# A change to a kernel

A Trainium2 kernel in raw Bass. Each change is traced through the code before it is run; then its result is given, and at the end why.

## The inputs

From the reference program:

~~~python
kernel_name = 'mk_conv_preact_d2_conv_nchw128_r4_6f4025'
_drawn_inputs = setup_inputs
def setup_inputs(seed: int=0):
    np.random.seed(seed)
    _w = jnp.asarray
    def _rec_inputs():
        import jax
        import jax.numpy as jnp
        _gk = jax.random.key(seed)
        x = -7.109e-05 + 0.9999 * jax.random.normal(jax.random.fold_in(_gk, 1), (8, 32, 64, 64), jnp.float32)
        return x
    x = _rec_inputs()
    def _L0_conv_setup():
        import jax, jax.numpy as jnp
        import numpy as np
        B, CIN, COUT, NH, M1, M2, H, W = (8, 32, 32, 1, 32, 32, 64, 64)
        HC = COUT // NH
        key = jax.random.key(seed)
        k1, k2, k3 = jax.random.split(key, 3)
        x = jax.random.normal(k1, (B, CIN, H, W), jnp.float32)
        scales = jnp.asarray(0.01 * 2.0 ** np.arange(NH), jnp.float32)
        weight = jax.random.normal(k2, (NH, HC, HC, M1, M2), jnp.float32) * scales[:, None, None, None, None]
        fc_w = jax.random.normal(k3, (COUT, CIN), jnp.float32) * np.float32(np.sqrt(2.0 / (CIN + COUT)))
        fc_b = jnp.zeros((COUT,), jnp.float32)
        return {'x': x, 'weight': weight, 'fc_w': fc_w, 'fc_b': fc_b}
    _L0_conv_all = _L0_conv_setup()
    _L0_conv_in = {k: v for k, v in _L0_conv_all.items() if k in ('weight', 'fc_w', 'fc_b')}
    del _L0_conv_all
    def _L1_conv_setup():
        import jax, jax.numpy as jnp
        from jax import lax
        import numpy as np
        B, CIN, COUT, H, W = (16, 32, 32, 32, 32)
        K_NUM, KH, KW = (16, 3, 3)
        key = jax.random.key(seed)
        k1, k2, k3 = jax.random.split(key, 3)
        x = jax.random.normal(k1, (B, CIN, H, W), dtype=jnp.float32)
        dft_weight = jax.random.normal(k2, (K_NUM, COUT, CIN, KH, KW, 2), dtype=jnp.float32) * 0.1
        ksm_w = jax.random.normal(k3, (K_NUM, CIN), dtype=jnp.float32) * 0.05
        bias = jnp.zeros((COUT,), dtype=jnp.float32)
        fbm_scale = jnp.ones((1, COUT, 1, 1), dtype=jnp.float32)
        return {'x': x, 'dft_weight': dft_weight, 'ksm_w': ksm_w, 'bias': bias, 'fbm_scale': fbm_scale}
    _L1_conv_all = _L1_conv_setup()
    _L1_conv_in = {k: v for k, v in _L1_conv_all.items() if k in ('dft_weight', 'ksm_w', 'bias', 'fbm_scale')}
    del _L1_conv_all
    return {'x': x, 'L0_conv_weight': _L0_conv_in['weight'], 'L0_conv_fc_w': _L0_conv_in['fc_w'], 'L0_conv_fc_b': _L0_conv_in['fc_b'], 'L1_conv_dft_weight': _L1_conv_in['dft_weight'], 'L1_conv_ksm_w': _L1_conv_in['ksm_w'], 'L1_conv_bias': _L1_conv_in['bias'], 'L1_conv_fbm_scale': _L1_conv_in['fbm_scale']}
def setup_inputs(seed=0):
    import zlib
    import numpy as np
    out = dict(_drawn_inputs(seed))
    spreads = {'L0_conv_fc_b': (0.0, 0.1), 'L1_conv_bias': (0.0, 0.1), 'L1_conv_fbm_scale': (1.0, 0.2)}
    factors = {}
    for name, (base, spread) in spreads.items():
        noise = np.random.default_rng([zlib.crc32(name.encode()), seed]).standard_normal(out[name].shape)
        drawn = base * np.exp(spread * noise) if base else spread * noise
        out[name] = jnp.asarray(drawn.astype(out[name].dtype))
    for name, factor in factors.items():
        out[name] = (out[name] * factor).astype(out[name].dtype)
    return out
~~~

## The kernel

This version passes the check below. Parts that the changes do not touch are left out, as marked.

~~~python
from contextlib import ExitStack
import numpy as np
import concourse.bass as bass
from concourse import mybir
F32 = mybir.dt.float32
ALU = mybir.AluOpType
ACT = mybir.ActivationFunctionType
AX_X = mybir.AxisListType.X
B, C, H, W = 8, 32, 64, 64
M1 = 32
NPIX = H * W
EPS = 1e-5
K_NUM = 16
CLIP = 10.0
SLOTS = 3
# ... lines 16 to 28 stand in the diff
NPARAM = P_SCALE_ROW + 32
def constants():
    th = 2 * np.pi / H
    m = np.arange(M1)
    h = np.arange(H)
    out = np.zeros((128, NCONST), np.float64)
    def put(name, a):
        k = 128 * CONSTS.index(name)
        out[:, k:k + 128] = a.reshape(128, 128)
    a = np.zeros((2, H, 2, 2, 8, 4))
    for p in range(2):
        for mg in range(4):
            t = th * np.outer(h, 8 * mg + np.arange(8))
            a[p, :, 0, p, :, mg] = np.cos(t)
            a[p, :, 1, p, :, mg] = -np.sin(t)
    put("fwd_h", a)
    t = th * np.outer(h, m)
    a = np.zeros((2, W, 2, 2, M1))
    a[0, :, 0, 0], a[0, :, 0, 1] = np.cos(t), -np.sin(t)
    a[1, :, 0, 0], a[1, :, 0, 1] = np.sin(t), np.cos(t)
    put("fwd_w", a)
    for name, (fr, fi) in (("inv_re", (np.cos, lambda t: -np.sin(t))), ("inv_im", (np.sin, np.cos))):
        a = np.zeros((2, 8, 4, 2, 2, H))
        for x in range(2):
            for ml in range(8):
                for mg in range(4):
                    t = th * (8 * mg + ml) * h
                    a[x, ml, mg, 0, x] = fr(t)
                    a[x, ml, mg, 1, x] = fi(t)
        put(name, a)
    a = np.zeros((2, 2, M1, 2, W))
    weight = np.where(m == 0, 1.0, 2.0)[:, None] / NPIX
    for y in range(2):
        a[0, y, :, y] = weight * np.cos(th * np.outer(m, h))
        a[1, y, :, y] = -weight * np.sin(th * np.outer(m, h))
    put("inv_w", a)
    put("mean_c", np.tile(np.eye(32), (4, 4)) / NPIX)
    put("eye", np.tile(np.eye(32), (4, 4)))
    a = np.zeros((128, 4, 32))
    for k in range(K_NUM):
        a[k, k % 4] = 1
        out[k, MASKK + k // 4] = 1
# ... lines 71 to 79 stand in the diff
    with ExitStack() as ctx:
        def sb(name, n):
            return ctx.enter_context(nc.sbuf_tensor(name, [128, n], F32))
        def sem(name):
            return ctx.enter_context(nc.semaphore(name))
        cst = sb("cst", NCONST)
        prm = sb("prm", NPARAM)
        x_buf = sb("x_buf", 4 * C * W)
        t_buf = sb("t_buf", 8192)
        y_buf = sb("y_buf", B * UB * WP)
        w_buf = sb("w_buf", B * (UB + 1) * WP)
        bd_buf = sb("bd_buf", 4096)
        q_buf = sb("q_buf", 4096)
        sq_trash, att_diag = q_buf[:, 0:2048], q_buf[:, 2048:2560]
        r_buf = sb("r_buf", 4096)
        taps = sb("taps", 4 * TAP_N)
# ... lines 96 to 103 stand in the diff
        def const(name):
# ... lines 105 to 124 stand in the diff
            return xh[:, k // 2, 8 * (k % 2):8 * (k % 2) + 8]
        def x_squares(k):
            at = 1024 * (k % 2)
            return q_buf[:, at:at + 1024].rearrange("p (c q w) -> p c q w", q=2, w=W)
        mixed = q_buf[:].rearrange("p (nl b ml g) -> p nl b ml g", nl=8, b=B, ml=8)
        r_modes = r_buf[:].rearrange("p (g o y n) -> p g o y n", g=2, y=2, o=32)
# ... lines 131 to 137 stand in the diff
        g2 = {k: st2[:, 48 + 8 * i:56 + 8 * i].rearrange("p (g b) -> p g b", g=2) for i, k in enumerate(names)}
        rd1, rsum = st2[:, 136:137], st2[:, 137:138]
        soft = sb("soft", 2 * 32)
        scale_row = prm[:, P_SCALE_ROW:P_SCALE_ROW + 32]
        scale_in = sb("scale_in", 32)
# ... lines 143 to 151 stand in the diff
        xb_in = [sem(f"xb_in{b}") for b in range(B)]
        stored = [sem(f"stored{k}") for k in range(2)]
        f1_done = sem("f1_done"); stat_done = sem("stat_done"); f2_done = sem("f2_done")
        mix_done = sem("mix_done"); fc_done = sem("fc_done"); i1_done = sem("i1_done")
        i2_done = sem("i2_done"); sum_done = sem("sum_done"); logits_done = sem("logits_done")
        spread_done = sem("spread_done"); agg_done = sem("agg_done")
        conv_done = sem("conv_done"); bias_done = sem("bias_done")
        sq_ready = sem("sq_ready"); y_act = sem("y_act"); std_ready = sem("std_ready")
        mixed_ready = sem("mixed_ready"); r_act = sem("r_act"); t_act = sem("t_act")
        sq2_ready = sem("sq2_ready"); std2_ready = sem("std2_ready"); exp_ready = sem("exp_ready")
        w1_ready = sem("w1_ready"); out_act = sem("out_act")
        y_dve = sem("y_dve"); sq_used = sem("sq_used"); mixed_dve = sem("mixed_dve")
        var_ready = sem("var_ready"); bd_ready = sem("bd_ready"); fcd_ready = sem("fcd_ready")
        r_dve = sem("r_dve"); t_dve = sem("t_dve"); xa_ready = sem("xa_ready"); out_dve = sem("out_dve")
        kern_ready = sem("kern_ready")
        var2_ready = sem("var2_ready"); pool_ready = sem("pool_ready"); mdiag_ready = sem("mdiag_ready")
        sigmoid_ready = sem("sigmoid_ready"); num_ready = sem("num_ready"); ksum_ready = sem("ksum_ready")
# ... lines 169 to 175 stand in the diff
        users += [("fc", k) for k in range(4)]
        users += [("i1", k) for k in range(5)] + [("i2", k) for k in range(4)]
        users += [("i1", k) for k in range(5, 8)] + [("i2", k) for k in range(4, 8)]
        users += [("conv", b) for b in range(B)]
        slot_of = {}
        for u in users:
            slot_of[u] = len(slot_of) % SLOTS
        slot_of.update({("f1", k): 2 for k in range(8)})
        slot_of.update({("f2", k): k for k in range(3)})
        slot_of.update({("mix", k): k % 3 for k in range(4)})
        first = users.index(("fc", 0))
# ... lines 187 to 193 stand in the diff
                 "conv": lambda k: [(out_act, k + 1), (out_dve, k + 1)]}
        def take_slot(pe, user):
            before = [u for u in users[:users.index(user)] if slot_of[u] == slot_of[user]]
            if before:
                stage, k = before[-1]
                for s, v in freed[stage](k):
                    pe.wait_ge(s, v)
            return slot[slot_of[user]]
        def f2_bank(k, xx):
            if k == 3:
                return (aggp, small)[xx][:]
            return slot[slot_of["f2", k]][:, 512 * xx:512 * xx + 512]
        def mixed_part(ml, xx):
            ps = slot[slot_of["mix", ml]][:, 512 * xx:512 * xx + 512]
            return mixed[:, :, :, 4 * xx + ml, :], ps.rearrange("p (nl b g) -> p nl b g", nl=8, b=B)
        def turned(k, half, g):
            dst = r_modes[:, g].rearrange("p o y (nq nl) -> p y nq o nl", nq=4)[:, :, :, :, 2 * k + half]
            c0 = 512 * half + 256 * g
            return dst, slot[slot_of["fc", k]][:, c0:c0 + 256].rearrange("p (y q o) -> p y q o", y=2, q=4)
        def columns(k, side):
# ... lines 214 to 227 stand in the diff
            sp.dma_start(cst[:, 0:128], consts[:, 0:128]).then_inc(fwd_h_in, 16)
            for k in range(8):
# ... lines 230 to 247 stand in the diff
            for n, b in enumerate((0, 2, 1, 3, 4, 6, 5, 7)):
                sp.wait_ge(xa_ready, 4 * (n // 2 + 1))
                sp.dma_start(xb[0:64, b, 1:UB + 1, 1:W + 1], xa[64:128, b, :, 1:W + 1]).then_inc(xb_in[b], 16)
                sp.dma_start(xb[64:128, b, 0:UB, 1:W + 1], xa[0:64, b, :, 1:W + 1]).then_inc(xb_in[b], 16)
            for b in range(B):
                sp.wait_ge(out_act, b + 1)
                parts = 2 if b == B - 1 else 1
                for n in range(parts):
                    if n == parts - 1:
                        sp.wait_ge(out_dve, b + 1)
                    us = slice(UB // parts * n, UB // parts * (n + 1))
                    for j in range(4):
                        sp.dma_start(out[b].rearrange("c (u j) w -> j c u w", j=4)[j, :, us],
                                     ost[32 * j:32 * j + 32, b % 2].rearrange("c (u w) -> c u w", w=W)[:, us]
                                     ).then_inc(stored[b % 2], 16)
            sp.wait_ge(stored[0], 16 * 4 * (B // 2))
# ... lines 264 to 278 stand in the diff
                nonlocal steps
                steps += 1
                ins.then_inc(pool, 1)
                gp.wait_ge(pool, steps)
            def tt(o, p, q, op):
                step(nc.gpsimd.tensor_tensor(o, p, q, op))
            def scaled(o, p, f):
                step(nc.gpsimd.tensor_scalar(o, p, f, None, ALU.mult))
            def n3(t):
                return dft_t[:, t, :].rearrange("p (u k) -> p u k", u=3)
            for z in range(2):
                tt(n3(z), a[:, z, 1], a[:, z, 2], ALU.add)
                tt(n3(2 + z), a[:, z, 1], a[:, z, 2], ALU.subtract)
            for z in range(2):
                tt(dft_v[:, z, :, 0], a[:, z, 0], n3(z), ALU.add)
# ... lines 294 to 296 left out
            for z in range(2):
                tt(n3(z), n3(z), a[:, z, 0], ALU.add)
            assert steps == DFT_READ
            for z, first, second in ((0, ALU.subtract, ALU.add), (1, ALU.add, ALU.subtract)):
                tt(dft_v[:, z, :, 1], n3(z), n3(3 - z), first)
                tt(dft_v[:, z, :, 2], n3(z), n3(3 - z), second)
            re, im = dft_v[:, 0], dft_v[:, 1]
            def row(kh):
                return tap[:, :, 3 * kh:3 * kh + 3, :].rearrange("p k t i -> p t k i")
            def by_kernel(t):
                return t.rearrange("p v (k i) -> p v k i", k=4)
            tt(n3(0), re[:, 1], re[:, 2], ALU.add)
            tt(n3(1), im[:, 1], im[:, 2], ALU.subtract)
            tt(row(0), by_kernel(re[:, 0]), by_kernel(n3(0)), ALU.add)
            scaled(n3(2), n3(0), -0.5)
            scaled(n3(1), n3(1), SIN60)
            tt(n3(3), n3(2), re[:, 0], ALU.add)
            tt(row(1), by_kernel(n3(3)), by_kernel(n3(1)), ALU.subtract)
            tt(row(2), by_kernel(n3(3)), by_kernel(n3(1)), ALU.add)
            nc.gpsimd.memset(tap_n[:, :, 288:289], 3.0).then_inc(taps_ready, 1)
        @block.scalar
        def _(act):
# ... lines 319 to 352 stand in the diff
                    act.activation(*turned(k, 0, g), ACT.Copy).then_inc(r_act, 1)
            def copy_t(k):
# ... lines 355 to 362 stand in the diff
                act.wait_ge(xa_ready, 2 * k + 2)
                for y in range(2):
                    if n >= 1:
                        act.wait_ge(sq2_ready, 2 * n - 1 + y)
                    act.activation(sq_trash[:, 512 * y:512 * y + 512].rearrange("p (u w) -> p u w", u=8),
                                   xa[:, 4 * g + 2 * y + x, 8 * half:8 * half + 8, 1:W + 1], ACT.Square,
                                   accum_out=part[:, g, 1, 2 * y + x, half:half + 1]).then_inc(sq2_ready, 1)
# ... lines 370 to 372 left out
            def softmax(g):
                z = soft[0:K_NUM, 32 * g:32 * g + 32]
                act.wait_ge(logits_done, g + 1)
                act.activation(z[:, 0:4], small[0:K_NUM, 64:68], ACT.Exp, scale=-1.0 / NPIX).then_inc(exp_ready, 1)
                act.wait_ge(sigmoid_ready, g + 1)
                act.activation(z[:, 12:16], z[:, 8:12], ACT.Exp).then_inc(exp_ready, 1)
            def weights(g):
                act.wait_ge(kern_ready, g + 1)
                kt = kern[:, 576:864]
                for i in range(4):
                    for kh in range(3):
                        j = kh + 1
                        act.activation(conv_w[1][32 * j:32 * j + 32, 96 * (4 * g + i):96 * (4 * g + i) + 96],
                                       kt[32 * i:32 * i + 32, 96 * kh:96 * kh + 96], ACT.Copy).then_inc(w1_ready, 1)
# ... lines 387 to 412 left out
            for b in range(2, B):
                out_copy(b)
        @block.vector
        def _(v):
            done = 0
            def chain(ins):
                nonlocal done
                done += 1
                ins.then_inc(dve, 1)
                v.wait_ge(dve, done)
# ... lines 423 to 453 stand in the diff
                k, xx = divmod(n, 2)
                z = f2_bank(k, xx).rearrange("p (b r n) -> p n b r", r=2, b=B)
                rstd = rstd1.unsqueeze(1).unsqueeze(3).broadcast_to([128, M1, B, 2])
                v.wait_ge(f2_done, n + 1)
                if n >= 2:
# ... lines 459 to 466 stand in the diff
                                                         op0=ALU.mult, op1=ALU.mult))
# ... lines 468 to 482 stand in the diff
                                    mask4.unsqueeze(2).broadcast_to([128, 4, 32]),
# ... lines 484 to 491 stand in the diff
                    nc.vector.tensor_copy(*turned(k, 1, g)).then_inc(r_dve, 1)
            def copy_t(k):
# ... lines 494 to 501 stand in the diff
                v.wait_ge(i2_done, k + 1)
                ps = slot[slot_of["i2", k]][:].rearrange("p (u y w) -> p u y w", u=8, y=2)
                for y in range(2):
                    b = 4 * g + 2 * y + x
                    us = slice(8 * half, 8 * half + 8)
                    nc.vector.scalar_tensor_tensor(
                        out=xa[:, b, us, 1:W + 1], in0=ps[:, :, y, :], scalar=mean1[:, b:b + 1],
                        in1=xr[:, b, us, :], op0=ALU.subtract, op1=ALU.add,
                        accum_out=part[:, g, 0, 2 * y + x, half:half + 1]).then_inc(xa_ready, 1)
            def bcast(ap, *shape):
                whole = list(ap.shape) + list(shape)
                for _ in shape:
                    ap = ap.unsqueeze(len(ap.shape))
                return ap.broadcast_to(whole)
            def row_sums(g):
                v.wait_ge(xa_ready, 8 * (g + 1))
                chain(nc.vector.tensor_reduce(g2["rowsum"][:, g], part[:, g, 0], AX_X, ALU.add))
            def variance(g):
                mean, msq = avg[:, g, 0], avg[:, g, 1]
                v.wait_ge(sum_done, g + 1)
                chain(nc.vector.tensor_reduce(avg[:, g], small[:, 32:48].rearrange("p (s b h) -> p s b h", s=2, b=4),
                                              AX_X, ALU.add))
                chain(nc.vector.tensor_tensor(g2["t"][:, g], mean, mean, ALU.mult))
                nc.vector.scalar_tensor_tensor(out=g2["var"][:, g], in0=msq, scalar=EPS, in1=g2["t"][:, g],
                                               op0=ALU.add, op1=ALU.subtract).then_inc(var2_ready, 1)
            def pooled(g):
# ... lines 528 to 531 left out
                nc.vector.tensor_tensor(g2["pool"][:, g], g2["centred"][:, g], g2["rstd"][:, g], ALU.mult).then_inc(pool_ready, 1)
            def scales(g):
                nc.vector.tensor_tensor(g2["mdiag"][:, g], avg[:, g, 0], mask4, ALU.mult).then_inc(mdiag_ready, 1)
                chain(nc.vector.tensor_tensor(g2["rdiag"][:, g], g2["rstd"][:, g], mask4, ALU.mult))
                chain(nc.vector.tensor_reduce(rd1, g2["rdiag"][:, g], AX_X, ALU.add))
                chain(nc.vector.scalar_tensor_tensor(out=g2["const"][:, g], in0=mean1[:, 4 * g:4 * g + 4],
                                                     scalar=bconst[:, 0:1], in1=avg[:, g, 0], op0=ALU.add, op1=ALU.add))
# ... lines 539 to 544 left out
            def by_group(g):
                z = soft[0:K_NUM, 32 * g:32 * g + 32]
                v.wait_ge(exp_ready, 2 * g + 2)
                nc.vector.tensor_tensor(z[:, 16:32].rearrange("p (k b) -> p k b", k=4),
                                        z[:, 12:16].unsqueeze(1).broadcast_to([K_NUM, 4, 4]),
                                        cst[0:K_NUM, MASKK:MASKK + 4].unsqueeze(2).broadcast_to([K_NUM, 4, 4]),
                                        ALU.mult).then_inc(num_ready, 1)
            def attention(g):
                v.wait_ge(spread_done, g + 1)
                nc.vector.tensor_tensor(
                    att_diag.rearrange("p (k b o) -> p k b o", b=4, k=4),
                    small[:, 128:144].rearrange("p (k b) -> p k b", k=4).unsqueeze(3).broadcast_to([128, 4, 4, 32]),
                    eye32.unsqueeze(1).unsqueeze(1).broadcast_to([128, 4, 4, 32]), ALU.mult).then_inc(att_ready, 1)
            def kernels(g):
# ... lines 559 to 569 left out
                nc.vector.tensor_tensor(kt[:, 128:160], kt[:, 128:160], eye32, ALU.add).then_inc(kern_ready, 1)
                v.wait_ge(kern_ready, g + 1)
                for i in range(4):
                    for kh in range(3):
                        at = 96 * (4 * g + i)
                        nc.vector.tensor_copy(conv_w[0][32 * kh:32 * kh + 32, at:at + 96],
                                              kt[32 * i:32 * i + 32, 96 * kh:96 * kh + 96]).then_inc(w0_ready, 1)
                nc.vector.tensor_reduce(ks, kt.rearrange("p (t o) -> p o t", t=9), AX_X, ALU.add).then_inc(ksum_ready, 1)
# ... lines 578 to 584 left out
            def bias_total(g):
                v.wait_ge(bias_done, g + 1)
                nc.vector.tensor_tensor(g2["btot"][:, g], g2["const"][:, g], small[:, 160:164],
                                        ALU.subtract).then_inc(bias_ready, 1)
            def out_copy(b):
# ... lines 590 to 594 left out
                nc.vector.tensor_scalar(ost[:, b % 2, 512:1024], slot[slot_of["conv", b]][:, 512:1024],
                                        g2["btot"][:, b // 4, b % 4:b % 4 + 1], None, ALU.add).then_inc(out_dve, 1)
# ... lines 597 to 631 left out
            out_copy(2)
            bias_total(1)
            for b in range(3, B):
                out_copy(b)
        @block.tensor
# ... lines 637 to 663 stand in the diff
                for b in (2 * s, 2 * s + 1):
                    col = 64 * b
                    for h in range(2):
                        f = 4 * ml + 2 * h
                        last = pe.matmul(ps[64 * h:64 * h + 64, col:col + 64],
                                         y_rows[:, b, f:f + 2, :].rearrange("w g c -> w (g c)"), const("fwd_w")[:, 0:64],
                                         start=True, stop=True)
# ... lines 671 to 689 stand in the diff
                pe.wait_ge(bd_act, 2 * (ml + 1))
                pe.wait_ge(modes_in[ml], 16)
                for xx in range(2):
                    for nl in range(8):
                        col = 512 * xx + 64 * nl
# ... lines 695 to 701 stand in the diff
                for half in range(2):
                    for bb in range(4):
                        last = pe.matmul(ps[:, 512 * half + 128 * bb:512 * half + 128 * bb + 128],
                                         mixed[:, 2 * k + half, 2 * bb:2 * bb + 2].rearrange("p b m g -> p (b m g)"),
                                         fc_diag[:], start=True, stop=True)
                    last.then_inc(fc_done, 1)
            def i1(k):
                ps = take_slot(pe, ("i1", k))
                g, c0 = k // 4, 8 * (k % 4)
                for i in range(8):
                    for ri, matrix in ((0, "inv_re"), (1, "inv_im")):
                        last = pe.matmul(ps[64 * ri:64 * ri + 64, 128 * i:128 * i + 128],
                                         r_modes[:, g, c0 + i].rearrange("p y n -> p (y n)"), const(matrix),
                                         start=True, stop=True)
                    if k == 7 and i == 3:
                        last.then_inc(i1_done, 1)
                last.then_inc(i1_done, 1)
            def i2(k, bank):
                ps = take_slot(pe, ("i2", k)) if bank == 0 else slot[slot_of["i2", k]]
                g, x, u0 = k // 4, (k // 2) % 2, 8 * (k % 2)
                for u in range(4 * bank, 4 * bank + 4):
                    h = 4 * (u0 + u)
                    last = pe.matmul(ps[:, 128 * u:128 * u + 128],
                                     t_rows[:, g, x, h:h + 4, :].rearrange("p j c -> p (j c)"), const("inv_w"),
                                     start=True, stop=True)
                if bank == 1:
                    last.then_inc(i2_done, 1)
# ... lines 729 to 739 left out
            def spread(g):
# ... lines 741 to 743 left out
            def aggregate(g):
                pe.wait_ge(att_ready, g + 1)
                if g == 0:
                    pe.wait_ge(taps_ready, 1)
                for kg in range(4):
                    last = pe.matmul(aggp[:, 0:TAP_N], att_diag[:, 128 * kg:128 * kg + 128], tap_n[:, kg],
                                     start=(kg == 0), stop=(kg == 3))
                last.then_inc(agg_done, 1)
            def mean_through_kernels(g):
                pe.wait_ge(ksum_ready, g + 1)
                pe.wait_ge(mdiag_ready, g + 1)
                for j in range(4):
                    last = pe.matmul(small[32 * j:32 * j + 32, 160:164], kern[:, 864:896], g2["mdiag"][:, g],
                                     start=True, stop=True)
                last.then_inc(bias_done, 1)
            def conv(b, half):
                if half == 0:
                    g = b // 4
                    if b % 4 == 0:
                        pe.wait_ge(w_zero, 2)
# ... lines 764 to 768 left out
                ps = slot[slot_of["conv", b]]
                u0 = 8 * half
                for kw in range(3):
                    for j, (r, src, u) in enumerate(((1, xb, u0), (0, xa, u0), (1, xa, u0), (0, xb, u0 + 1))):
                        last = pe.matmul(ps[32 * j:32 * j + 32, 512 * half:512 * half + 512], cw[r][:, b, kw, :],
                                         src[:, b, u:u + 8, kw:kw + W], start=(kw == 0), stop=(kw == 2))
                last.then_inc(conv_done, 1)
            pe.wait_ge(fwd_h_in, 16)
# ... lines 777 to 793 stand in the diff
                mix(ml)
# ... lines 795 to 802 stand in the diff
            for k in range(4):
                i1(k)
            pe.wait_ge(r_act, 8)
            pe.wait_ge(r_dve, 8)
# ... lines 807 to 846 left out
def kernel(**inputs):
# ... lines 848 to 855 left out
    arrays = {"x": array("x"), "w_modes": np.ascontiguousarray(modes), "dft_w": array("L1_conv_dft_weight"),
              "params": np.tile(params, (4, 1)), "consts": constants()}
# ... lines 858 to 863 left out
~~~

## The check

Each version is built for the chip and then run in the instruction-level simulator with its race detector on. The run must end, and the outputs must be finite and agree with the reference within bounds. A version can fail by a data race, a semaphore race, a deadlock, NaN or inf, wrong values, a read of memory that it has not written, or a refusal by the build. The simulator fills memory that was never written with NaN and refuses most reads of bytes that still belong to an earlier tile. The race detector takes semaphore waits and drains, with what follows from them, as order. Queue order serves between TensorE's matmuls and transposes, except in the row-tile case below; on another engine it does not order a compute instruction's write after an earlier compute instruction's read, whatever the distance. It also counts as data races, when nothing orders them, two engines on one PSUM bank and 32-partition quadrant, reads included; two matmuls from different row tiles of one tiling mode into one bank and quadrant; and two Pool instructions in which different Q7 cores both read or both write the same 16 partitions, the cores being counted from each operand's start partition. A wait on an engine's compute instruction covers its earlier compute instructions. Most reads of SBUF or PSUM bytes last written under another tensor's name are refused, padding included.

## Change 1, to the kernel above

~~~diff
--- before.py
+++ after.py
@@ -16,13 +16,12 @@
 WP = W + 2
 UB = 16
 SIN60 = float(np.sqrt(3.0) / 2)
-CONSTS = ["fwd_h", "fwd_w", "inv_re", "inv_im", "inv_w", "mean_c", "eye", "spread"]
+CONSTS = ["fwd_h", "fwd_w", "pick", "inv_re", "inv_im", "inv_w", "mean_c", "eye", "spread"]
+EPS1 = 128 * CONSTS.index("pick") + 96
+LATE = 128 * CONSTS.index("inv_re")
 MASK4 = 128 * len(CONSTS)
-HALF2 = MASK4 + 4
-MASKK = HALF2 + 2
-ONE = MASKK + 4
-EPS1 = ONE + 1
-NCONST = EPS1 + 1
+MASKK = MASK4 + 4
+NCONST = MASKK + 4
 TAP_N = 9 * 32 + 1
 DFT_READ = 12
 P_FC, P_KSM, P_FCB, P_BIAS, P_SCALE, P_SCALE_ROW = 0, 32, 48, 49, 50, 51
@@ -71,9 +70,10 @@
     put("spread", a)
     for j in range(4):
         out[32 * j:32 * j + 32, MASK4 + j] = 1
-    for p in range(2):
-        out[64 * p:64 * p + 64, HALF2 + p] = 1
-    out[:, ONE] = 1
+    a = np.zeros((4, 32, 128))
+    for c in range(32):
+        a[:, c, [c, 32 + c, 64 + 2 * (c // 2), 65 + 2 * (c // 2)]] = 1 / NPIX
+    put("pick", a)
     out[:, EPS1] = EPS
     return out.astype(np.float32)
 def spectral_then_attention_conv(nc, x, w_modes, dft_w, params, consts, out):
@@ -96,8 +96,8 @@
         conv_w = [sb(f"conv_w{r}", B * 3 * 32) for r in range(2)]
         fc_diag = sb("fc_diag", 128)
         row_sq = sb("row_sq", 8 * 16)[:].rearrange("p (s c q) -> p s c q", s=4, q=2)
-        stat1 = sb("stat1", 8 * 6)
-        sq_wide = sb("sq_wide", B * 32)[:].rearrange("p (b c x) -> p b c x", b=B, c=16)
+        stat1 = sb("stat1", 8 * 7)
+        ones_re, ones_par, picked = sb("ones_re", 128), sb("ones_par", 128), sb("picked", 96)
         bconst = sb("bconst", 2)
         kern = sb("kern", 3 * 288 + 32)
         st2 = sb("st2", 160)
@@ -105,20 +105,19 @@
             k = 128 * CONSTS.index(name)
             return cst[:, k:k + 128]
         mask4 = cst[:, MASK4:MASK4 + 4]
-        ones2 = cst[:, HALF2:HALF2 + 2]
-        one = cst[:, ONE:ONE + 1]
         eye32 = const("eye")[:, 0:32]
         xh = x_buf[:].rearrange("p (s c q w) -> p s c q w", s=4, c=16, q=2)
         xr = x_buf[:].rearrange("p (b u w) -> p b u w", b=B, u=UB)
         t_rows = t_buf[:].rearrange("p (g x h c) -> p g x h c", g=2, x=2, c=C)
         dft_sb = t_buf[:, 0:2304]
-        dft_v = t_buf[:, 4096:6400].rearrange("p (r u v k) -> p r u v k", r=2, u=3, v=3)
-        dft_t = t_buf[:, 6400:6400 + 4 * 384].rearrange("p (t n) -> p t n", t=4)
+        dft_v = bd_buf[:, 0:2304].rearrange("p (r u v k) -> p r u v k", r=2, u=3, v=3)
+        dft_t = bd_buf[:, 2304:2304 + 4 * 384].rearrange("p (t n) -> p t n", t=4)
         y_rows = y_buf[:, 0:8192].rearrange("p (b f c) -> p b f c", b=B, c=C)
         xa = y_buf[:].rearrange("p (b u w) -> p b u w", b=B, u=UB)
         xb = w_buf[:].rearrange("p (b u w) -> p b u w", b=B, u=UB + 1)
         modes = w_buf[:, 0:8192].rearrange("p (ml n xo) -> p ml n xo", xo=64, ml=4)
-        bd = [t[:].rearrange("p (g x n b r) -> p g x n b r", n=M1, x=2, b=B, g=4) for t in (bd_buf, r_buf)]
+        bd = [t.rearrange("p (g x n b r) -> p g x n b r", n=M1, x=2, b=B, g=4)
+              for t in (bd_buf[:], r_buf[:], x_buf[:, 0:4096], x_buf[:, 4096:8192])]
         zn = [t_buf[:, at:at + 512].rearrange("p (n b r) -> p n b r", n=M1, b=B) for at in (2304, 2816)]
         ost = bd_buf[:, 0:2048].rearrange("p (s n) -> p s n", s=2)
         def x_part(k):
@@ -131,7 +130,7 @@
         tap_n = taps[:].rearrange("p (k n) -> p k n", k=4)
         tap = tap_n[:, :, 0:288].rearrange("p k (t i) -> p k t i", t=9)
         cw = [t[:].rearrange("p (b k o) -> p b k o", b=B, k=3) for t in conv_w]
-        mean1, var1, std1, rstd1, dc1, tmp1 = (stat1[:, 8 * k:8 * k + 8] for k in range(6))
+        mean1, var1, std1, rstd1, dc1, tmp1, msq1 = (stat1[:, 8 * k:8 * k + 8] for k in range(7))
         part = st2[:, 0:32].rearrange("p (g s b h) -> p g s b h", g=2, s=2, b=4)
         avg = st2[:, 32:48].rearrange("p (g s b) -> p g s b", g=2, s=2)
         names = ["rowsum", "var", "std", "rstd", "pool", "mdiag", "rdiag", "btot", "t", "centred", "const"]
@@ -143,9 +142,10 @@
         slot = [ctx.enter_context(nc.psum_tensor(f"slot{i}", [128, 1024], F32)) for i in range(SLOTS)]
         small = ctx.enter_context(nc.psum_tensor("small", [128, 512], F32))
         aggp = ctx.enter_context(nc.psum_tensor("aggp", [128, 512], F32))
+        stat_bank = aggp, small
         fwd_h_in = sem("fwd_h_in"); cst_in = sem("cst_in"); prm_in = sem("prm_in")
         fwd_w_in = sem("fwd_w_in")
-        xh_in = [sem(f"xh_in{k}") for k in range(8)]
+        xh_in = [sem(f"xh_in{k}") for k in range(16)]
         modes_in = [sem(f"modes_in{k}") for k in range(4)]
         xr_in = [sem(f"xr_in{k}") for k in range(4)]
         dft_in = sem("dft_in")
@@ -169,7 +169,7 @@
         bias_ready = sem("bias_ready")
         att_ready = sem("att_ready"); w0_ready = sem("w0_ready"); pads_ready = sem("pads_ready")
         dve = sem("dve_done")
-        wide_ready = sem("wide_ready"); zn_ready = sem("zn_ready"); bd_act = sem("bd_act")
+        ones_ready = sem("ones_ready"); stat_read = sem("stat_read"); zn_ready = sem("zn_ready"); bd_act = sem("bd_act")
         bd_zero = sem("bd_zero"); w_zero = sem("w_zero"); pool = sem("pool_done"); taps_ready = sem("taps_ready")
         users = [("f2", 0), ("f2", 1)] + [("f1", k) for k in range(8)] + [("f2", 2)]
         users += [("mix", k) for k in range(4)]
@@ -187,7 +187,7 @@
         slot_of.update({u: (slot_of["f2", 2] + n) % SLOTS for n, u in enumerate(users[first:])})
         freed = {"f1": lambda k: [(y_act, k + 1), (y_dve, k + 1)],
                  "f2": lambda k: [(bd_ready, 2 * (k + 1))],
-                 "mix": lambda k: [(mixed_ready, k + 1), (mixed_dve, k + 1)],
+                 "mix": lambda k: [(mixed_dve, 2 * k + 2)] if k < 3 else [(mixed_ready, 1), (mixed_dve, 7)],
                  "fc": lambda k: [(r_act, 2 * (k + 1)), (r_dve, 2 * (k + 1))],
                  "i1": lambda k: [(t_act, k + 1), (t_dve, k + 1)],
                  "i2": lambda k: [(xa_ready, 2 * (k + 1))],
@@ -214,14 +214,14 @@
             g, c0 = k // 4, 8 * (k % 4)
             return (t_rows[:, g, :, :, c0 + 4 * side:c0 + 4 * side + 4],
                     slot[slot_of["i1", k]][:, 512 * side:512 * side + 512].rearrange("p (c x h) -> p x h c", c=4, x=2))
-        def y_part(k, half):
-            s, c0 = k // 2, 16 * (k % 2) + 8 * half
-            return (y_rows[:, 2 * s:2 * s + 2, :, c0:c0 + 8],
-                    slot[slot_of["f1", k]][:, 512 * half:512 * half + 512].rearrange("p (q c f) -> p q f c", q=2, c=8))
+        def y_part(k, q):
+            s, c0 = k // 2, 16 * (k % 2)
+            return (y_rows[:, 2 * s + q, :, c0:c0 + 16],
+                    slot[slot_of["f1", k]][:, 512 * q:512 * q + 512].rearrange("p (c f) -> p f c", c=16))
         def load_rows(eng, k, q):
             b, c0 = 2 * (k // 2) + q, 16 * (k % 2)
             eng.dma_start(x_part(k)[:, :, q, :], x[b, c0:c0 + 16].rearrange("(c x) h w -> (x h) c w", x=2)
-                          ).then_inc(xh_in[k], 16)
+                          ).then_inc(xh_in[2 * k + q], 16)
         block = ctx.enter_context(nc.Block())
         @block.sync
         def _(sp):
@@ -230,18 +230,19 @@
                 for q in range(2):
                     load_rows(sp, k, q)
                 if k == 1:
-                    sp.dma_start(cst[:, 128:192], consts[:, 128:192]).then_inc(fwd_w_in, 16)
-                    sp.dma_start(cst[:, 256:NCONST], consts[:, 256:NCONST]).then_inc(cst_in, 16)
+                    sp.dma_start(cst[:, 128:EPS1 + 1], consts[:, 128:EPS1 + 1]).then_inc(fwd_w_in, 16)
             for ml in range(4):
                 sp.dma_start(modes[:, ml].rearrange("p n xo -> p (n xo)"), w_modes[:, ml]).then_inc(modes_in[ml], 16)
-                if ml == 0:
-                    sp.dma_start(dft_sb.rearrange("p (k n) -> p k n", k=4),
-                                 dft_w.rearrange("(kg kl) o i kh kw z -> (kl o) kg (i kh kw z)", kg=4)).then_inc(dft_in, 16)
+                if ml == 1:
+                    sp.dma_start(cst[:, LATE:NCONST], consts[:, LATE:NCONST]).then_inc(cst_in, 16)
+            sp.dma_start(dft_sb.rearrange("p (k n) -> p k n", k=4),
+                         dft_w.rearrange("(kg kl) o i kh kw z -> (kl o) kg (i kh kw z)", kg=4)).then_inc(dft_in, 16)
             sp.dma_start(prm[:], params).then_inc(prm_in, 16)
             sp.wait_ge(f1_done, 16)
-            sp.wait_ge(sq_ready, 8)
-            sp.wait_ge(mix_done, 6)
+            sp.wait_ge(sq_ready, 9)
             for b in (0, 2, 1, 3, 4, 6, 5, 7):
+                if b in (0, 4):
+                    sp.wait_ge(mix_done, 6 if b == 0 else 8)
                 for j in range(4):
                     sp.dma_start(xr[32 * j:32 * j + 32, b],
                                  x[b].rearrange("c (u j) w -> j c u w", j=4)[j]).then_inc(xr_in[2 * (b // 4) + b % 2], 16)
@@ -264,15 +265,27 @@
             sp.wait_ge(stored[1], 16 * 4 * (B // 2 + 1))
         @block.gpsimd
         def _(gp):
+            for n, (ap, value) in enumerate(((ones_re[:], 0.0), (ones_re[0:64], 1.0), (ones_par[:], 0.0),
+                                             (ones_par[0:64, 0:128:2], 1.0), (ones_par[64:128, 1:128:2], 1.0))):
+                nc.gpsimd.memset(ap, value).then_inc(ones_ready, 1)
+                gp.wait_ge(ones_ready, n + 1)
             nc.gpsimd.memset(bd_buf[:], 0.0).then_inc(bd_zero, 1)
+            gp.wait_ge(bd_zero, 1)
             nc.gpsimd.memset(r_buf[:], 0.0).then_inc(bd_zero, 1)
-            nc.gpsimd.wait_ge(bd_zero, 2)
+            gp.wait_ge(bd_zero, 2)
             nc.gpsimd.memset(conv_w[0][96:128, :], 0.0).then_inc(w_zero, 1)
             gp.wait_ge(w_zero, 1)
             nc.gpsimd.memset(conv_w[1][0:32, :], 0.0).then_inc(w_zero, 1)
+            gp.wait_ge(w_zero, 2)
+            gp.wait_ge(f1_done, 16)
+            gp.wait_ge(sq_ready, 9)
+            gp.wait_ge(bd_ready, 1)
+            nc.gpsimd.memset(x_buf[:, 0:4096], 0.0).then_inc(bd_zero, 1)
+            gp.wait_ge(bd_zero, 3)
+            nc.gpsimd.memset(x_buf[:, 4096:8192], 0.0).then_inc(bd_zero, 1)
+            gp.wait_ge(bd_zero, 4)
             gp.wait_ge(dft_in, 16)
-            gp.wait_ge(bd_ready, 1)
-            gp.wait_ge(w_zero, 2)
+            gp.wait_ge(mix_done, 2)
             a = dft_sb.rearrange("p (k u v z) -> p z v u k", u=3, v=3, z=2)
             steps = 0
             def step(ins):
@@ -319,34 +332,37 @@
             def copy_y(k):
                 act.wait_ge(f1_done, 2 * k + 1)
                 act.activation(*y_part(k, 0), ACT.Copy).then_inc(y_act, 1)
-            for k in range(8):
-                act.wait_ge(xh_in[k], 32)
+            def square_x(k, *qs):
+                sq, src = x_squares(k), x_part(k)
+                for q in qs:
+                    act.wait_ge(xh_in[2 * k + q], 16)
+                if len(qs) == 1:
+                    sq, src = sq[:, :, qs[0]], src[:, :, qs[0]]
                 if k >= 2:
                     act.wait_ge(sq_used, k - 1)
-                act.activation(x_squares(k), x_part(k), ACT.Square).then_inc(sq_ready, 1)
+                act.activation(sq, src, ACT.Square).then_inc(sq_ready, 1)
+            for k in range(7):
+                square_x(k, 0, 1)
                 copy_y(k)
+            square_x(7, 0)
+            square_x(7, 1)
+            copy_y(7)
             act.wait_ge(var_ready, 1)
             act.activation(std1, var1, ACT.Sqrt, bias=cst[:, EPS1:EPS1 + 1]).then_inc(std_ready, 1)
             def blocks(n):
                 k, xx = divmod(n, 2)
                 act.wait_ge(zn_ready, n + 1)
                 if k >= 2:
-                    act.wait_ge(mix_done, 2 * (k - 1))
+                    act.wait_ge(bd_zero, k + 1)
                 for g in range(1, 4):
                     ps = slice(32 * g, 32 * g + 32)
-                    ins = act.activation(bd[k % 2][ps, g, xx], zn[n % 2][ps], ACT.Copy)
+                    ins = act.activation(bd[k][ps, g, xx], zn[n % 2][ps], ACT.Copy)
                 ins.then_inc(bd_act, 1)
-            def copy_mixed(ml):
-                act.wait_ge(mix_done, 2 * ml + 1)
-                act.activation(*mixed_part(ml, 0), ACT.Copy).then_inc(mixed_ready, 1)
             act.wait_ge(bd_zero, 2)
-            for n in range(6):
+            for n in range(8):
                 blocks(n)
-            copy_mixed(0)
-            blocks(6)
-            blocks(7)
-            for ml in range(1, 4):
-                copy_mixed(ml)
+            act.wait_ge(mix_done, 7)
+            act.activation(*mixed_part(3, 0), ACT.Copy).then_inc(mixed_ready, 1)
             for k in range(4):
                 act.wait_ge(fc_done, 2 * k + 1)
                 for g in range(2):
@@ -355,8 +371,6 @@
                 act.wait_ge(i1_done, k + 1)
                 if k == 0:
                     act.wait_ge(pool, DFT_READ)
-                if k == 4:
-                    act.wait_ge(taps_ready, 1)
                 act.activation(*columns(k, 0), ACT.Copy).then_inc(t_act, 1)
             def squares(k, n):
                 g, x, half = k // 4, (k // 2) % 2, k % 2
@@ -423,31 +437,34 @@
             def copy_y(k):
                 v.wait_ge(f1_done, 2 * k + 2)
                 nc.vector.tensor_copy(*y_part(k, 1)).then_inc(y_dve, 1)
-            def sum_squares(k):
-                v.wait_ge(sq_ready, k + 1)
-                nc.vector.tensor_reduce(row_sq[:, k // 2, 8 * (k % 2):8 * (k % 2) + 8], x_squares(k), AX_X,
-                                        ALU.add).then_inc(sq_used, 1)
-            def widen(s):
-                v.wait_ge(sq_used, 2 * s + 2)
-                nc.vector.tensor_tensor(
-                    sq_wide[:, 2 * s:2 * s + 2],
-                    row_sq[:, s].rearrange("p c q -> p q c").unsqueeze(3).broadcast_to([128, 2, 16, 2]),
-                    ones2.unsqueeze(1).unsqueeze(1).broadcast_to([128, 2, 16, 2]), ALU.mult).then_inc(wide_ready, 1)
+            def sum_squares(k, q=None):
+                sq, dst = x_squares(k), row_sq[:, k // 2, 8 * (k % 2):8 * (k % 2) + 8]
+                if q is not None:
+                    sq, dst = sq[:, :, q], dst[:, :, q]
+                v.wait_ge(sq_ready, k + 1 + (q or 0))
+                nc.vector.tensor_reduce(dst, sq, AX_X, ALU.add).then_inc(sq_used, 1)
+            def pick(s):
+                v.wait_ge(stat_done, s + 1)
+                nc.vector.tensor_tensor(picked[:], stat_bank[s % 2][:, 0:96], const("pick")[:, 0:96],
+                                        ALU.mult).then_inc(stat_read, 1)
+                v.wait_ge(stat_read, s + 1)
+                nc.vector.tensor_reduce(msq1[:, 2 * s:2 * s + 2], picked[:, 64:96].rearrange("p (c q) -> p q c", q=2),
+                                        AX_X, ALU.add)
+                chain(nc.vector.tensor_reduce(mean1[:, 2 * s:2 * s + 2], picked[:, 0:64].rearrange("p (b c) -> p b c", b=2),
+                                              AX_X, ALU.add))
             for k in range(7):
                 sum_squares(k)
                 copy_y(k)
-                if k == 1:
-                    v.wait_ge(cst_in, 16)
-                if k % 2:
-                    widen(k // 2)
-            sum_squares(7)
+                if k == 2:
+                    v.wait_ge(fwd_w_in, 16)
+                if k in (3, 5, 6):
+                    pick(k // 2 - 1 if k < 6 else 2)
+            sum_squares(7, 0)
+            sum_squares(7, 1)
             copy_y(7)
-            widen(3)
-            v.wait_ge(stat_done, 1)
-            chain(nc.vector.tensor_scalar(mean1, small[:, 0:8], 1.0 / NPIX, None, ALU.mult))
+            pick(3)
             chain(nc.vector.tensor_tensor(tmp1, mean1, mean1, ALU.mult))
-            nc.vector.scalar_tensor_tensor(out=var1, in0=small[:, 8:16], scalar=1.0 / NPIX, in1=tmp1, op0=ALU.mult,
-                                           op1=ALU.subtract).then_inc(var_ready, 1)
+            nc.vector.tensor_tensor(var1, msq1, tmp1, ALU.subtract).then_inc(var_ready, 1)
             v.wait_ge(std_ready, 1)
             chain(nc.vector.reciprocal(rstd1, std1))
             def operand(n):
@@ -459,8 +476,8 @@
                     v.wait_ge(bd_act, n - 1)
                 nc.vector.tensor_tensor(zn[n % 2], z, rstd, ALU.mult).then_inc(zn_ready, 1)
                 if k >= 2:
-                    v.wait_ge(mix_done, 2 * (k - 1))
-                ins = nc.vector.tensor_tensor(bd[k % 2][0:32, 0, xx], z[0:32], rstd[0:32], ALU.mult)
+                    v.wait_ge(bd_zero, k + 1)
+                ins = nc.vector.tensor_tensor(bd[k][0:32, 0, xx], z[0:32], rstd[0:32], ALU.mult)
                 if n == 0:
                     chain(ins)
                     chain(nc.vector.scalar_tensor_tensor(out=dc1, in0=mean1, scalar=float(NPIX), in1=rstd1,
@@ -468,15 +485,10 @@
                     dc = bd[0][0:32, 0, 0, 0, :, 0]
                     ins = nc.vector.tensor_tensor(dc, dc, dc1[0:32], ALU.subtract)
                 ins.then_inc(bd_ready, 1)
-            def copy_mixed(ml):
-                v.wait_ge(mix_done, 2 * ml + 2)
-                nc.vector.tensor_copy(*mixed_part(ml, 1)).then_inc(mixed_dve, 1)
             v.wait_ge(bd_zero, 2)
-            for n in range(6):
+            for n in range(8):
                 operand(n)
-            copy_mixed(0)
-            operand(6)
-            operand(7)
+            v.wait_ge(cst_in, 16)
             v.wait_ge(prm_in, 16)
             nc.vector.tensor_tensor(fc_diag[:].rearrange("p (q o) -> p q o", q=4),
                                     prm[:, P_FC:P_FC + 32].unsqueeze(1).broadcast_to([128, 4, 32]),
@@ -484,8 +496,11 @@
                                     ALU.mult).then_inc(fcd_ready, 1)
             chain(nc.vector.tensor_tensor(bconst[:, 0:1], prm[:, P_BIAS:P_BIAS + 1], prm[:, P_SCALE:P_SCALE + 1], ALU.mult))
             chain(nc.vector.tensor_tensor(bconst[:, 0:1], bconst[:, 0:1], prm[:, P_FCB:P_FCB + 1], ALU.add))
-            for ml in range(1, 4):
-                copy_mixed(ml)
+            for ml in range(4):
+                for xx in range(2):
+                    if (ml, xx) != (3, 0):
+                        v.wait_ge(mix_done, 2 * ml + xx + 1)
+                        nc.vector.tensor_copy(*mixed_part(ml, xx)).then_inc(mixed_dve, 1)
             for k in range(4):
                 v.wait_ge(fc_done, 2 * k + 2)
                 for g in range(2):
@@ -494,8 +509,6 @@
                 v.wait_ge(i1_done, k + 1 if k < 7 else 9)
                 if k == 0:
                     v.wait_ge(pool, DFT_READ)
-                if k == 4:
-                    v.wait_ge(taps_ready, 1)
                 nc.vector.tensor_copy(*columns(k, 1)).then_inc(t_dve, 1)
             def add_x(k):
                 g, x, half = k // 4, (k // 2) % 2, k % 2
@@ -637,27 +650,25 @@
         def _(pe):
             def f1(k):
                 ps = slot[slot_of["f1", k]]
-                pe.wait_ge(xh_in[k], 32)
-                for half in range(2):
+                for q in range(2):
+                    pe.wait_ge(xh_in[2 * k + q], 16)
                     if k:
-                        pe.wait_ge((y_act, y_dve)[half], k)
-                    for q in range(2):
-                        for i in range(4):
-                            col = 512 * half + 256 * q + 64 * i
-                            for ri in range(2):
-                                last = pe.matmul(ps[64 * ri:64 * ri + 64, col:col + 64], x_part(k)[:, 4 * half + i, q, :],
-                                                 const("fwd_h")[:, 64 * ri:64 * ri + 64], start=True, stop=True)
+                        pe.wait_ge((y_act, y_dve)[q], k)
+                    for i in range(8):
+                        col = 512 * q + 64 * i
+                        for ri in range(2):
+                            last = pe.matmul(ps[64 * ri:64 * ri + 64, col:col + 64], x_part(k)[:, i, q, :],
+                                             const("fwd_h")[:, 64 * ri:64 * ri + 64], start=True, stop=True)
                     last.then_inc(f1_done, 1)
-            def first_sums(s):
-                pe.wait_ge(wide_ready, s + 1)
-                for b in (2 * s, 2 * s + 1):
-                    for g in range(4):
-                        pe.matmul(small[32 * g:32 * g + 32, b:b + 1], y_rows[:, b, 0, :], ones2[:, 0:1], start=True, stop=True)
-                    for g in range(4):
-                        last = pe.matmul(small[32 * g:32 * g + 32, 8 + b:9 + b], sq_wide[:, b].rearrange("p c x -> p (c x)"),
-                                         one, start=True, stop=True)
-                if s == 3:
-                    last.then_inc(stat_done, 1)
+            def sums(s):
+                pe.wait_ge(y_act, 2 * s + 2)
+                pe.wait_ge(y_dve, 2 * s + 2)
+                if s >= 2:
+                    pe.wait_ge(stat_read, s - 1)
+                pe.matmul(stat_bank[s % 2][:, 0:64], ones_re[:], y_rows[:, 2 * s:2 * s + 2, 0, :], start=True, stop=True)
+                pe.wait_ge(sq_used, 2 * s + 2 if s < 3 else 9)
+                pe.matmul(stat_bank[s % 2][:, 64:96], ones_par[:], row_sq[:, s].rearrange("p c q -> p (c q)"),
+                          start=True, stop=True).then_inc(stat_done, 1)
             def f2_part(k, xx, s):
                 ps = f2_bank(k, xx)
                 ml = 4 * xx + k
@@ -671,19 +682,16 @@
                 if s == 3:
                     last.then_inc(f2_done, 1)
             def f2(k):
-                if k < 3:
+                if k == 2:
                     take_slot(pe, ("f2", k))
                 for xx in range(2):
-                    if (k, xx) == (3, 1):
-                        pe.wait_ge(bd_ready, 1)
+                    if k == 3:
+                        pe.wait_ge(stat_read, 3 + xx)
                     for s in range(4):
                         f2_part(k, xx, s)
-            def pair(s):
-                pe.wait_ge(y_act, 2 * s + 2)
-                pe.wait_ge(y_dve, 2 * s + 2)
-                f2_part(0, 0, s)
-                f2_part(0, 1, s)
-                first_sums(s)
+            def pair(k, s):
+                f2_part(k, 0, s)
+                f2_part(k, 1, s)
             def mix(ml):
                 ps = take_slot(pe, ("mix", ml))
                 pe.wait_ge(bd_ready, 2 * (ml + 1))
@@ -695,7 +703,7 @@
                         for nq in range(4):
                             n = 8 * nq + nl
                             last = pe.matmul(ps[32 * nq:32 * nq + 32, col:col + 64], modes[:, ml, n, 32 * xx:32 * xx + 32],
-                                             bd[ml % 2][:, :, xx, n].rearrange("p g b r -> p b g r"), start=True, stop=True)
+                                             bd[ml][:, :, xx, n].rearrange("p g b r -> p b g r"), start=True, stop=True)
                     last.then_inc(mix_done, 1)
             def fc(k):
                 ps = take_slot(pe, ("fc", k))
@@ -777,17 +785,23 @@
             for k in range(3):
                 f1(k)
             pe.wait_ge(fwd_w_in, 16)
-            pe.wait_ge(cst_in, 16)
-            pair(0)
+            pe.wait_ge(ones_ready, 5)
+            sums(0)
+            pair(0, 0)
             f1(3)
             f1(4)
-            pair(1)
+            sums(1)
+            pair(0, 1)
             f1(5)
             f1(6)
-            pair(2)
+            sums(2)
+            pair(0, 2)
             f1(7)
-            pair(3)
-            f2(1)
+            for s in range(3):
+                pair(1, s)
+            sums(3)
+            pair(0, 3)
+            pair(1, 3)
             f2(2)
             f2(3)
             for ml in range(4):
@@ -795,8 +809,9 @@
             pe.wait_ge(fcd_ready, 1)
             for k in range(4):
                 if k == 0:
-                    pe.wait_ge(mixed_ready, 4)
-                    pe.wait_ge(mixed_dve, 4)
+                    pe.wait_ge(mixed_ready, 1)
+                    pe.wait_ge(mixed_dve, 7)
+                    pe.wait_ge(cst_in, 16)
                 fc(k)
             pe.wait_ge(r_act, 7)
             pe.wait_ge(r_dve, 7)
~~~

### Trace

1. Hunks in order.
 - Constants: `pick` is inserted at block 2; `EPS1`, `MASK4`, `MASKK` and `NCONST` move; `LATE` is new; `HALF2` and `ONE` go.
 - Buffers: `stat1` grows to 56, `ones_re`, `ones_par` and `picked` are added, `sq_wide` goes. `dft_v` and `dft_t` move to `bd_buf`; `bd` becomes four buffers, two of them in `x_buf`.
 - `stat_bank = aggp, small`; `xh_in` becomes 16 semaphores; `ones_ready` and `stat_read` are new.
 - `freed["mix"]`, `y_part` and `load_rows` change.
 - SP: DMA order, and the xr waits on `mix_done`.
 - Pool: ones memsets, two `x_buf` memsets, wait `mix_done` 2.
 - ACT: split square for k=7, `blocks` waits on `bd_zero`, one mixed copy, `taps_ready` wait removed.
 - DVE: `pick`, seven mixed copies, moved `cst_in` wait, `taps_ready` wait removed.
 - PE: `f1` per q, `sums`, `pair(k, s)`, waits of `f2`, `mix` on `bd[ml]`, new main order.

2. Space. NCONST = 9·128+8 = 1160. Floats per partition: 1160+83+8192+8192+8448+8976+3·4096+1156+1536+128+128+56+352+2+896+160+64+32 = 51849, which is 207396 bytes. The Trainium skill's SBUF page leaves about 208 KiB. It fits with about 5,400 bytes left.

3. Constants. `EPS1` = 256+96 = 352. It is written after `put("pick", a)`, and only columns 0:96 of pick are multiplied. The DMA `cst[:, 128:EPS1 + 1]` loads 128..352; the late one loads 384..1159. Columns 353..383 are not loaded, and no printed line reads them. ACT reads `EPS1` after `var_ready`, and DVE waited `fwd_w_in` at k=2 before that. `mask4` for `fc_diag` comes after DVE's `cst_in`; PE waits `cst_in` before `fc(0)`, ahead of `inv_re`.

4. f1 layout. Column 512q+64i+32x+f holds channel 2i+x, since fwd_h columns within one ri are (parity, mode). `"p (c f) -> p f c"` with c=16 gives exactly channel 2i+x. The destination `y_rows[:, 2 * s + q, :, c0:c0 + 16]` is [128,32,16]. ACT takes bank 0 of slot 2, DVE bank 1. For k=3, q=0 waits `y_act` 3 and q=1 waits `y_dve` 3, so each bank is emptied first. `f1_done` reaches 16.

5. Statistics by value. `ones_re` is 1 on partitions 0..63, the real part; frequency index 0 is mode 0, so every output partition gets the image sums for (b, c). `pick` keeps c = p%32 for both images, times 1/NPIX. `ones_par` sends input partitions 0..63 (even channels) to even outputs and 64..127 to odd. Column 2·(c//2)+q of the second part is channel pair c//2 of image q, so `"p (c q) -> p q c"` gives the right mean square. `var1 = msq1 - tmp1` is the old formula. The values agree. Do `ones_*` exist first? Five Pool memsets, each waited, and `pe.wait_ge(ones_ready, 5)` closes it.

6. Statistics by order. Could PE overwrite a bank that DVE still reads? `sums(2)` waits `stat_read` 1 (pick 0, aggp); `sums(3)` waits 2 (pick 1, small). `f2(3)` waits 3 before aggp and 4 before small. DVE reads only after `stat_done` s+1, which sits on the second matmul, so both results are in. Both matmuls use `start=True` on disjoint columns and nothing accumulates, so clearing the bits loses nothing. Operands span 128 input partitions, so there is a single row tile.

7. `picked` reuse. The product is waited through `stat_read` s+1 before the reduces. The msq reduce carries no increment, but the mean reduce after it is in `chain`, whose wait covers the earlier one, so the next `picked` write and the `tmp1` and `var1` reads are ordered.

8. Can the early phase deadlock?
 - PE runs f1(0..2), then `sums(0)` needing y 2 and `sq_used` 2. At k=1 DVE gives `y_dve` 2 and `sq_used` 2, and ACT gives `y_act` 2.
 - f1(4) needs `y_dve` 4, which copy_y(3) gives before pick(0).
 - `sums(1)` needs y 4 and `sq_used` 4. f1(6) needs `y_dve` 6: copy_y(5) comes after pick(0), whose `sums(0)` is done, and before pick(1).
 - `sums(2)` is issued after f1(6) and needs 6 and 6. DVE's k=6 copy needs `f1_done` 14, then pick(2) needs `stat_done` 3, which `sums(2)` supplies without waiting on k=6.
 - f1(7) needs `y_dve` 7. `sums(3)` needs y 8 and `sq_used` 9 = 7+2.
 - No cycle.

9. Split squares. `sq_ready` goes 1..7, then 8 and 9; `sum_squares(7, 0)` waits 8, (7,1) waits 9. `square_x(7, ...)` waits `sq_used` 6, so k=5 has left that half of `q_buf`. Does DVE reading q=0 meet ACT writing q=1? The bytes are disjoint runs of 64 floats. Shapes are [128,8,64] into [128,8].

10. f2 counts. pair(1,0..2) is issued after y waits of at least 6. pair(0,3) gives `f2_done` 1 and 2, pair(1,3) gives 3 and 4, f2(2) gives 5 and 6, f2(3) gives 7 and 8. This matches `operand(n)` waiting n+1. Slots 0 and 1 have no earlier user; f2(2) takes slot 2 after y 8.

11. `x_buf` as `bd[2]` and `bd[3]`. Pool waits `f1_done` 16 (PE readers) and `sq_ready` 9 (ACT readers) before its memsets. Both writers wait `bd_zero` 3 for k=2 and 4 for k=3. The earlier memsets each have a wait, so the count is unambiguous. `bd_ready` 1 comes from operand(0), which needs only `bd_zero` 2: no cycle. The xr loads: images 0..3 fill floats 0..4095 after `mix_done` 6 (ml=2 done), and images 4..7 fill 4096..8191 after `mix_done` 8. `mix(ml)` itself waited `bd_ready` and `bd_act` 2(ml+1), so all writers are covered.

12. DFT in `bd_buf`. `bd[0]` is read only by mix(0), and Pool waits `mix_done` 2. The zeroing memset was waited. `ost` shares `bd_buf[:, 0:2048]`: its first writes follow conv. The ACT half of `out_copy` and the start of the DVE half are left out; the conv data path itself passes through `aggregate(0)` with `pe.wait_ge(taps_ready, 1)`, Pool's last instruction. So `ost` is written after the DFT has ended.

13. Is the removed `taps_ready` wait at k=4 still needed? It guarded `t_buf` from 4096 up, where `dft_v` lived. Only `dft_sb` (0..2303) remains there, and `pool` 12 at k=0 guards that. `zn` at 2304..3327 does not overlap `dft_sb`.

14. Mixed copies. `mixed_dve` is 2, 4, 6 after ml 0, 1, 2 and 7 after (3,1); ACT adds `mixed_ready` 1 for (3,0). mix(3) takes slot 0 after mix(0) and waits `mixed_dve` 2. DVE reaches those copies after operand(7), whose needs are `f2_done` 8, `bd_act` 6 and `bd_zero` 4, none depending on mix(3). The constant and parameter DMAs are issued before SP's first wait. DVE copying (0,0) while PE writes bank 1 uses different banks, as do ACT on (3,0) and DVE on (3,1). `q_buf` is free by then: PE waited `sq_used` 9 before any mix. `fc(0)` waits `mixed_dve` 7 and `mixed_ready` 1.

15. `r_buf` holds `bd[1]`; `r_modes` is written after `fc_done`, behind mix(1) on PE. `zn` reuse keeps `bd_act` n-1 for DVE and `zn_ready` n+1 for ACT.

16. No fault remains in the printed lines. The riskiest access is the Pool memset of `x_buf` followed by its reuse for xr; `gp.wait_ge(f1_done, 16)`, `gp.wait_ge(sq_ready, 9)`, the `bd_zero` waits and SP's `mix_done` 6 and 8 close it. The residual risk is a left-out line that uses a removed name or wait. The forecast is a pass.

Verdict before the run: it passes the check (chance of passing: 88 in 100).

### Result

The version passed the check. It also gave the right result on a Trainium2 chip.

## Why change 1 passed

A near version failed with a data race:

~~~text
PsumBankConflict: PSUM bank conflict (core 0): PE WRITE(small) and the earlier DVE READ(small) both use PSUM bank 6, partitions 0-31, and nothing orders them: the earlier instruction is DVE instruction #9 and engine PE is only synchronized with DVE instructions through #8.
Prior Instruction I-509 : DVE TensorTensor wait:S[stat_done]>=1 out=[dt.float32@picked_set:[[96, 128], [1, 96]]] in=[dt.float32@small_set:[[512, 128], [1, 96]], dt.float32@cst_set+256:[[1160, 128], [1, 96]]] op=AluOpType.mult  update:S[dve_done]++1
[cut]
~~~

From that version to this one:

~~~diff
--- before.py
+++ after.py
@@ -143,4 +143,5 @@
         small = ctx.enter_context(nc.psum_tensor("small", [128, 512], F32))
         aggp = ctx.enter_context(nc.psum_tensor("aggp", [128, 512], F32))
+        stat_bank = aggp, small
         fwd_h_in = sem("fwd_h_in"); cst_in = sem("cst_in"); prm_in = sem("prm_in")
         fwd_w_in = sem("fwd_w_in")
@@ -169,5 +170,5 @@
         att_ready = sem("att_ready"); w0_ready = sem("w0_ready"); pads_ready = sem("pads_ready")
         dve = sem("dve_done")
-        ones_ready = sem("ones_ready"); zn_ready = sem("zn_ready"); bd_act = sem("bd_act")
+        ones_ready = sem("ones_ready"); stat_read = sem("stat_read"); zn_ready = sem("zn_ready"); bd_act = sem("bd_act")
         bd_zero = sem("bd_zero"); w_zero = sem("w_zero"); pool = sem("pool_done"); taps_ready = sem("taps_ready")
         users = [("f2", 0), ("f2", 1)] + [("f1", k) for k in range(8)] + [("f2", 2)]
@@ -445,5 +446,7 @@
             def pick(s):
                 v.wait_ge(stat_done, s + 1)
-                chain(nc.vector.tensor_tensor(picked[:], small[:, 96 * s:96 * s + 96], const("pick")[:, 0:96], ALU.mult))
+                nc.vector.tensor_tensor(picked[:], stat_bank[s % 2][:, 0:96], const("pick")[:, 0:96],
+                                        ALU.mult).then_inc(stat_read, 1)
+                v.wait_ge(stat_read, s + 1)
                 nc.vector.tensor_reduce(msq1[:, 2 * s:2 * s + 2], picked[:, 64:96].rearrange("p (c q) -> p q c", q=2),
                                         AX_X, ALU.add)
@@ -661,7 +664,9 @@
                 pe.wait_ge(y_act, 2 * s + 2)
                 pe.wait_ge(y_dve, 2 * s + 2)
-                pe.matmul(small[:, 96 * s:96 * s + 64], ones_re[:], y_rows[:, 2 * s:2 * s + 2, 0, :], start=True, stop=True)
+                if s >= 2:
+                    pe.wait_ge(stat_read, s - 1)
+                pe.matmul(stat_bank[s % 2][:, 0:64], ones_re[:], y_rows[:, 2 * s:2 * s + 2, 0, :], start=True, stop=True)
                 pe.wait_ge(sq_used, 2 * s + 2 if s < 3 else 9)
-                pe.matmul(small[:, 96 * s + 64:96 * s + 96], ones_par[:], row_sq[:, s].rearrange("p c q -> p (c q)"),
+                pe.matmul(stat_bank[s % 2][:, 64:96], ones_par[:], row_sq[:, s].rearrange("p c q -> p (c q)"),
                           start=True, stop=True).then_inc(stat_done, 1)
             def f2_part(k, xx, s):
@@ -681,6 +686,6 @@
                     take_slot(pe, ("f2", k))
                 for xx in range(2):
-                    if (k, xx) == (3, 1):
-                        pe.wait_ge(bd_ready, 1)
+                    if k == 3:
+                        pe.wait_ge(stat_read, 3 + xx)
                     for s in range(4):
                         f2_part(k, xx, s)
~~~

The change is most fragile where TensorE writes statistics while VectorE is still reading earlier ones. The near version kept all four results in `small`, at columns `96 * s`, so the columns were disjoint but the bank was shared.

Its message names a DVE read of `small` by I-509, waiting `stat_done` 1, which is `pick(0)`. Eight DVE instructions precede it: four `sum_squares` and four `copy_y`. "Only synchronized with DVE instructions through #8" matches `pe.wait_ge(y_dve, 2 * s + 2)` with s = 1. The PE write is therefore likely the first matmul of `sums(1)`; its instruction is not printed.

The rule comes from the check and the message: two engines on one bank and 32-partition quadrant need an order, whatever the columns. The Trainium skill's PSUM page says such an overlap raises a hardware error.

`stat_bank[s % 2]` sends `sums(1)` to `small` while `pick(0)` reads `aggp`. Reuse is ordered by `pe.wait_ge(stat_read, s - 1)`: `sums(2)` waits 1 and `sums(3)` waits 2. `f2(3)` then waits `stat_read` 3 before `aggp` and 4 before `small`. Each `pick` increments `stat_read` on the instruction that reads PSUM. The simulator pass shows this ordering, and the chip run separately gave the right result.

The trace in hindsight. The forecast was right. Step 6 decided it: it gives each reuse of `aggp` and `small` its `stat_read` value, and step 8 finds no cycle in the early phase, though it does not name the `stat_read` waits.

Step 11 is false in "needs only `bd_zero` 2": `operand(0)` also waits `f2_done` 1 and follows the `std_ready` wait. Neither depends on the new Pool memsets of `x_buf`, so no cycle arises.

Step 12 is false in "`bd[0]` is read only by mix(0)": DVE also reads it in `tensor_tensor(dc, dc, dc1[0:32], ALU.subtract)`. `mix(0)` waits `bd_ready` 2, so `mix_done` 2 covers that read.

Step 12 rested partly on left-out lines for `ost`; the pass settles that for the simulator. Step 16 ranked `x_buf` as riskiest, while the near run failed on the statistics bank.

To carry over. When statistics matmuls are interleaved with VectorE reads of earlier results, check order per PSUM bank and quadrant, not per column range, and match each bank reuse to a wait that covers the reading instruction, for example by an increment on it or on a later compute instruction of its engine.
